# A change to a kernel

A Trainium2 kernel in raw Bass. Each change is traced through the code before it is run; then its result is given, and at the end why.

## The inputs

From the reference program:

~~~python
kernel_name = 'mk_decoder_postln_d1_seqx_r8_5a9664'
~~~

The reference program's inputs, by name, type and shape:

~~~text
x: float32 [64, 64, 128]
ctx_1024: float32 [64, 64, 128]
L0_attn_mask: bool [4, 256]
L0_attn_W_qk: float32 [128, 1024]
L0_attn_W_v: float32 [128, 128]
L0_attn_W_out: float32 [128, 128]
L0_attn_b_out: float32 [128]
L0_attn_conv: float32 [8, 21]
L0_xattn_w_igate: float32 [4, 384]
L0_xattn_b_igate: float32 [4]
L0_xattn_w_fgate: float32 [4, 384]
L0_xattn_b_fgate: float32 [4]
L0_xattn_ln_weight: float32 [128]
L0_ffn_shared_up: float32 [1, 128, 512]
L0_ffn_shared_down: float32 [1, 512, 128]
L0_ffn_routed_up: float32 [8, 128, 512]
L0_ffn_routed_down: float32 [8, 512, 128]
L0_ffn_router_w: float32 [128, 8]
~~~

## The kernel

This version passes the check below. Parts that the changes do not touch are left out, as marked.

~~~python
import concourse.bass as bass
from concourse import mybir
from contextlib import ExitStack
F32 = mybir.dt.float32
F32R = mybir.dt.float32r
BF16 = mybir.dt.bfloat16
I32 = mybir.dt.int32
ALU = mybir.AluOpType
ACT = mybir.ActivationFunctionType
AX = mybir.AxisListType
P = 128
B, S, D = 64, 64, 128
NT = B * S // P
GT = 4
NG = NT // GT
W = GT * P
H, DQ = 8, 64
DV = D // H
MAXPOS = 10
NH, DH = 4, 32
FF, E = 512, 8
FC = FF // P
FILL_TILES = 2 * NT + E
SLOT_TILES = FILL_TILES - 1
PAIRS = (8, 16, 24)
MATES = PAIRS[-1]
ALONE = SLOT_TILES - 2 * MATES
ENTRIES = MATES + ALONE
EARLY = 3 * NT // 4
# ... lines 30 to 36 stand in the diff
ROW = D + 2
GATE, DEST = D, D + 1
DUMP = 9
REG = B * S + P
NR = NG // 2
RT = 2 * GT
BIG = 1e30
LN_EPS = 1e-5
N_CONST, N_TABLES, N_MASK = 16, 26, 17
class Steps:
    def __init__(self, eng, sem):
        self.eng, self.sem, self.base, self.n = eng, sem, 0, 0
    def __call__(self, ins):
        self.n += 1
        ins.then_inc(self.sem, 1)
        self.eng.wait_ge(self.sem, self.base + self.n)
    def start(self, base):
        self.base, self.n = base, 0
def pause(eng, sem, value, passed):
    eng.wait_ge(sem, value)
    eng.sem_inc(passed, 1)
def spread(ap, shape):
    return ap.unsqueeze(len(shape) - 1).broadcast_to(shape)
def decoder_layer(nc, x, ctx_in, w_qk, w_v, w_out, b_out, conv, w_ig, b_ig, w_fg, b_fg, ln_w,
                  sh_up, sh_down, ro_up, ro_down, router_w, out):
    es = ExitStack()
    def sb(name, shape, dt=F32):
        return es.enter_context(nc.sbuf_tensor(name, shape, dt))
    def sem(name):
        return es.enter_context(nc.semaphore(name))
    pair = es.enter_context(nc.psum_tensor("pair", [P, 2, 512], F32))
    bank = [pair[:, n, :] for n in range(2)]
    bank += [es.enter_context(nc.psum_tensor(f"bank{n}", [P, 512], F32)) for n in range(2, 8)]
    x_tok = x.rearrange("(t a) s d -> (a s) t d", a=2)
    ctx_tok = ctx_in.rearrange("(t a) s d -> (a s) t d", a=2)
    out_tok = out.rearrange("(t a) s d -> (a s) t d", a=2)
    conv_pad = nc.dram_tensor("conv_pad", (H, P), F32, kind="Internal").ap()
    slots = nc.dram_tensor("slots", (E * REG + FILL_TILES * P, ROW), F32, kind="Internal").ap()
    routed = nc.dram_tensor("routed", (2 * B * S + DUMP * P, D), F32, kind="Internal").ap()
    tkr = sb("tkr", [P, NT, ROW])
    tok = tkr[:, :, 0:D]
    x2T = sb("x2T", [P, NT * P])
    total_in = sb("total_in", [P, NT, D])
    wup = sb("wup", [P, E * FF])
    wdn = sb("wdn", [P, E * FC * D])
    sup = sb("sup", [P, FF])
    sdn = sb("sdn", [P, FC, D])
    ident = sb("ident", [P, P])
# ... lines 85 to 96 left out
    bias = sb("bias", [P, H, S])
# ... lines 98 to 105 left out
    flip = sb("flip", [S, P])
    xT = sb("xT", [P, W])
    zbuf = sb("zbuf", [P, max(H * W, NT * ROW)])
    z = [a[:, 0:H * W].rearrange("p (h w) -> p h w", h=H) for a in (zbuf, wup)]
    tk1 = zbuf[:, 0:NT * ROW].rearrange("p (t r) -> p t r", r=ROW)
    prob = sb("prob", [P, GT, H * S])
# ... lines 112 to 121 left out
    stats = sb("stats", [P, GT, 6])
# ... lines 123 to 128 left out
    hankel = probT[0:S, :].rearrange("p (h s) -> p h s", h=H)
    xTp = [xT, x1T]
    cT = [sb(f"cT{n}", [P, W]) for n in range(2)]
    qblk = [sb(f"qblk{n}", [P, 2 * GT, NH, S]) for n in range(2)]
# ... lines 133 to 140 left out
    keep_s = sb("keep_s", [P, 2, S])
    drop_s = sb("drop_s", [P, 2, S])
    al = [sb(f"al{n}", [P, GT, 2, S]) for n in range(2)]
    onlymask = sb("onlymask", [P, 1])
    emul = sb("emul", [P, 1])
    rh = [sb(f"rh{n}", [P, 2, NH, S]) for n in range(2)]
# ... lines 147 to 150 left out
    decay = sb("decay", [P, 2, NH * S])
    cmat = sb("cmat", [P, 2, NH * S])
# ... lines 153 to 161 left out
    mvf = sb("mvf", [P, NT, 2])
    lnf = sb("lnf", [P, NT])
    rstdf = sb("rstdf", [P, NT])
    shift = sb("shift", [P, NT])
# ... lines 166 to 173 left out
    io_128 = sb("io_128", [1, NT])
    io_full = sb("io_full", [1, NT // 2])
    io_even = sb("io_even", [1, NT // 2])
# ... lines 177 to 182 left out
    slot = sb("slot", [P, 2, NT], I32)
# ... lines 184 to 186 left out
    gt = sb("gt", [1, E, NT])
    ntile = sb("ntile", [1, E])
    ctile = sb("ctile", [1, 2 * E])
    skip = sb("skip", [1, 2 * E])
    capf = sb("capf", [1, 2 * E + 1])
    used = sb("used", [1, E + 1])
    more = sb("more", [1, E])
    begin = sb("begin", [1, 2 * E + 1])
    left = sb("left", [1, 2 * E])
    step = sb("step", [1, 2 * E])
    tau0 = sb("tau0", [1, ALONE])
    free = vblk[0:1, :, :, :].rearrange("p t a d -> p (t a d)")
    tcmp = free[:, 0:ALONE * 2 * E].rearrange("p (n w) -> p n w", n=ALONE)
    tlate = sb("tlate", [1, ALONE])
    texp = sb("texp", [1, ALONE])
    texpi = sb("texpi", [1, ENTRIES], I32)
    toff = sb("toff", [1, ALONE])
    toffi = sb("toffi", [1, ENTRIES], I32)
    prefill = x2T[:, 0:DUMP * ROW].rearrange("p (b r) -> p b r", r=ROW)
    shT = [qblk[a][:, :, :, :].rearrange("p n h s -> p (n h s)").rearrange("p (c w) -> p c w", w=W) for a in range(2)]
    NX = 2 * NP
    xr = [zbuf[:, n * ROW:(n + 1) * ROW] for n in range(NX)]
    yr = [rh[0][:, :, :, :].rearrange("p a h s -> p (a h s)")[:, n * D:(n + 1) * D] for n in range(4)]
    xrT = cT[0][:, 0:2 * P].rearrange("p (a d) -> p a d", a=2)
    wst = [a[:, :, :].rearrange("p a b -> p (a b)") for a in (decay, cmat)]
    wst_hi, wst_lo = ([w[:, 4 * q:4 * q + 4, :].rearrange("p a b -> p (a b)") for q in range(2)] for w in (wq_hi, wq_lo))
    xp_hi, xp_lo = ([w[1][:, q * 2 * P:(q + 1) * 2 * P] for q in range(2)] for w in (xT_hi, xT_lo))
    x2_hi, x2_lo = ([w[:, 4 * n:4 * n + 4, :].rearrange("p a b -> p (a b)") for n in range(2)] for w in (wq_hi, wq_lo))
    sup_hi, sup_lo = xT_hi[0], xT_lo[0]
    hT = prob[:, 0:2, :]
    hTp = prob[:, :, :].rearrange("p (q b) (c a d) -> p q b c a d", q=2, c=2, a=2)
    y0, y1, fin = (a[:, :].rearrange("p (t d) -> p t d", d=D) for a in (wup, wdn, x2T))
    y0e = tkr[:, :, :].rearrange("p t r -> p (t r)")[:, 0:EARLY * D].rearrange("p (t d) -> p t d", d=D)
    names = """ld_tok ld_tok1 ld_wqk ld_conv ld_hank bias_ok qzero_ok ld_attn ld_small ld_gw ld_wup ld_wdn ld_sh cpad_ok
    const_p const_v wq_ok read_ok prep_ps gw_ok vsteps xT_ps xT_ok xhi_ok xlo_ok
    wqlo_ok z_ps z_ok s_ps v_ps v_ok logit_ok exp_ok pT_ps pT_ok av_ps o_ok oT_ps oT_ok pr_ps
    res_ok stat_ok mv_ok lnv_ok rstd_ok x1_ok asteps cs_ok x1T_ps x1T_ok cT_ps cT_ok g_ps
    vc_ps nrm_ok nsq_ok fabs_ok fexp_ok flog_ok igsteps rh_ok mrow_ok emx_ok floor_ok qblk_ok
    vals_ok vald_ok dd_ps decay_ok c_ok u_ps h_ok hsq_ok hva_ok hn_ok hln_ok hrs_ok res1_ok mv1_ok
    rstd1_ok x2_ok bsteps x2T_ps lg_ps lg_ok lmax_ok lexp_ok tokb_ok lnd_ok fl_ps hlw_ok
    tk_ok x2e_ok shift_ok rsteps hotb_ok rank_ps cum_ok slot_ok cnt_ok toff_ok iota_ok
    pre_ok mask_ok shu_ps sh_ok shd_ps shk_ps base_ok xr_ps xrT_ok up_ps wst_ok hT_ok y_ps y_ok passed_pool
    passed_dve keys_ok passed_pe mv2_ok rstd2_ok fina_ok find_ok tot_ps stored st_out early_ok wsa_ok""".split()
    s = {n: sem(n) for n in names}
    ld_xr = [sem(f"ld_xr{n}") for n in range(NP)]
    sc_y = [sem(f"sc_y{n}") for n in range(4)]
    ld_y = [sem(f"ld_y{n}") for n in range(EG)]
    scat = [sem(f"scat{n}") for n in range(NR)]
    al_ok = [sem(f"al_ok{k}") for k in range(GT)]
# ... lines 236 to 244 stand in the diff
        return len([n for n in range(g + 1) if A_TILES[n] < GT])
    def total(t):
        if t not in FIN:
            return total_in[:, t, :]
        b, k = FIN[t]
        return bank[b][:, k * D:(k + 1) * D]
    def x_bank(g):
        return bank[4 if g == 0 else 0]
    def places(r):
        return bank[5 if r < NR - 2 else 6][:, 264:264 + (RT + 1) * E]
    def up_bank(q, b):
        return bank[2 + 2 * q + b]
    BY_PE = [0, 5, 7]
    BY_DVE = [1, 2, 3, 4, 6]
    def c_bank(g):
        return bank[5 if g == 0 else 1]
    block = es.enter_context(nc.Block())
    @block.sync
    def _(sp):
        def load_x(g):
            r = slice(g * GT, g * GT + GT)
            if g > 1:
                sp.wait_ge(s["ld_tok"], 16 * (g - 1))
            sp.dma_start(tok[:, r, :], x_tok[:, r, :]).then_inc(s["ld_tok1" if g == 1 else "ld_tok"], 16)
        sp.dma_start(cin[:, :], conv).then_inc(s["ld_conv"], 16)
        load_x(0)
        sp.dma_start(wqk, w_qk).then_inc(s["ld_wqk"], 16)
        load_x(1)
        sp.dma_start(gw[0:NH, :], w_ig).then_inc(s["ld_gw"], 16)
        sp.dma_start(gw[NH:2 * NH, :], w_fg).then_inc(s["ld_gw"], 16)
        for dst, src in ((bi[:, :], bass.AP(tensor=b_ig.tensor, offset=0, ap=[[0, P // NH], [1, NH], [1, 1]])),
                         (bf[:, :], bass.AP(tensor=b_fg.tensor, offset=0, ap=[[0, 1], [0, P // NH], [1, NH]])),
                         (rw[:, :], router_w),
                         (lnw[:, :], bass.AP(tensor=ln_w.tensor, offset=0, ap=[[0, P], [1, D]]))):
            sp.dma_start(dst, src).then_inc(s["ld_small"], 16)
        sp.wait_ge(s["cpad_ok"], 3)
        sp.dma_start(conv_pad, cpad[:, :]).then_inc(s["stored"], 16)
        sp.wait_ge(s["stored"], 16)
        sp.dma_start(hankel, bass.AP(tensor=conv_pad.tensor, offset=0, ap=[[1, S], [P, H], [1, S]])).then_inc(s["ld_hank"], 16)
        for g in range(2, NG):
            load_x(g)
        sp.wait_ge(s["pre_ok"], 1)
        for n in range(FILL_TILES // DUMP):
            rows = slice(E * REG + n * DUMP * P, E * REG + (n + 1) * DUMP * P)
            if n > 0:
                sp.wait_ge(s["pr_ps"], 2 * n)
            sp.dma_start(slots[rows, :].rearrange("(b p) r -> p b r", p=P), prefill[:, :, :]).then_inc(s["st_out"], 16)
# ... lines 292 to 303 left out
        def second_copy(g):
            r = slice(g * GT, g * GT + GT)
# ... lines 306 to 309 left out
        def keys(g):
            sp.wait_ge(s["igsteps"], 4 * g + 3)
            for k in range(GT):
                r = slice(k * HR, k * HR + NH)
# ... lines 314 to 316 left out
        for g in range(2):
            keys(g + 1)
            context(g + 3)
        sp.wait_ge(s["iota_ok"], 1)
        sp.dma_start(wup[:, :].rearrange("p (e f) -> p e f", e=E), ro_up.rearrange("e h f -> h e f")).then_inc(s["ld_wup"], 16)
        for g in range(NG):
            second_copy(g)
            if g + 3 < NG:
                keys(g + 3)
            if g + 5 < NG:
                context(g + 5)
        def load_pair(p, m):
            row = sp.value_load(toffi[0:1, bass.ds(p, 1)], min_val=0, max_val=E * REG - 2 * P)
            both = zbuf[:, 2 * m * ROW:(2 * m + 2) * ROW].rearrange("p (a r) -> p a r", a=2)
            sp.dma_start(both, slots[bass.ds(row, 2 * P), :].rearrange("(a p) r -> p a r", p=P)).then_inc(ld_xr[m], 16)
        def pair_again(i, m):
            for n in (2 * m, 2 * m + 1):
                sp.wait_ge(sc_y[n % 4], 16 * (4 * i - 3 + n // 4))
            load_pair(i * NP + m, m)
        def pair_loop(lo, hi):
            with sp.Fori(lo, hi) as i:
                for m in range(NP):
                    pair_again(i, m)
        def load_alone(t):
            n = t % NX
            sp.wait_ge(sc_y[n % 4], 16 * ((t - NX) // 4 + 1))
            row = sp.value_load(toffi[0:1, t - MATES:t - MATES + 1], min_val=0, max_val=E * REG + (SLOT_TILES - 1) * P)
            sp.dma_start(xr[n][:, :], slots[bass.ds(row, P), :]).then_inc(ld_xr[n // 2], 16)
        sp.wait_ge(s["toff_ok"], 1)
        for b in range(NR // 2):
            sp.wait_ge(scat[b], 16 * 2 * RT)
        for m in range(NP):
            load_pair(m, m)
        sp.wait_ge(s["cnt_ok"], 1)
        for e in range(E):
            row = sp.value_load(padi[0:1, e:e + 1], min_val=0, max_val=E * REG - P)
            sp.dma_start(slots[bass.ds(row, P), :], slots[E * REG + e * P:E * REG + e * P + P, :]).then_inc(s["stored"], 16)
        sp.wait_ge(s["toff_ok"], 2)
        sp.wait_ge(scat[NR - 2], 16 * 2 * RT)
        pair_loop(PAIRS[0] // NP, PAIRS[1] // NP)
        sp.wait_ge(s["toff_ok"], 3)
        sp.wait_ge(scat[NR - 1], 16 * 2 * RT)
        sp.wait_ge(s["stored"], 16 * (1 + E))
        pair_loop(PAIRS[1] // NP, MATES // NP)
        sp.wait_ge(s["toff_ok"], 4)
        for t in range(2 * MATES, SLOT_TILES):
            load_alone(t)
# ... lines 364 to 371 stand in the diff
                sp.wait_ge(s["fina_ok"], a_done(g))
            if A_TILES[g] < GT:
                sp.wait_ge(s["find_ok"], d_done(g))
            sp.dma_start(out_tok[:, r, :], fin[:, r, :]).then_inc(s["stored"], 16)
        for n in range(4):
            sp.wait_ge(sc_y[n], 16 * len(range(n, FIRST_LATE, 4)))
        sp.wait_ge(s["base_ok"], NG)
        for g in range(EG):
# ... lines 380 to 392 stand in the diff
    def _(pool):
        st = Steps(pool, s["const_p"])
        def x_lo(g, q):
            pool.wait_ge(s["xhi_ok"], g + 1)
            if not isinstance(g, int) or g >= 2:
                pool.wait_ge(s["z_ps"], H * (g - 1))
            pool.wait_ge(s["xT_ok"], g + 1)
            pool.tensor_tensor(xT_lo[q][:, :], xTp[q][:, :], xT_hi[q][:, :], ALU.subtract).then_inc(s["xlo_ok"], 1)
        def bias_in(g):
            r = g4(g * GT) if not isinstance(g, int) else slice(g * GT, g * GT + GT)
            pool.wait_ge(s["ld_attn"], 16 * 3)
            pool.wait_ge(s["xT_ps"], g + 1)
            pool.tensor_tensor(tok[:, r, :], tok[:, r, :], bout[:, :].unsqueeze(1).broadcast_to([P, GT, D]), ALU.add)\
                .then_inc(s["tokb_ok"], 1)
        st(pool.memset(ident[:, :], 0.0))
        st(pool.affine_select(out=ident[:, :], in_=ident[:, :], compare_op=ALU.not_equal, fill=1.0,
                              base=0, pattern=[[-1, P]], channel_multiplier=1))
        st(pool.memset(flip[:, :], 0.0))
        st(pool.affine_select(out=flip[:, :].rearrange("p (a s) -> p a s", a=2), in_=flip[:, :].rearrange("p (a s) -> p a s", a=2),
                              compare_op=ALU.not_equal, fill=1.0, base=1 - S, pattern=[[0, 2], [1, S]], channel_multiplier=1))
        st(pool.memset(trib[:, :], 1.0))
        st(pool.affine_select(out=trib[:, :], in_=trib[:, :], compare_op=ALU.is_gt, fill=0.0, base=0,
                              pattern=[[1, P]], channel_multiplier=-1))
        st(pool.memset(cen[:, :], -1.0 / DH))
        for h in range(NH):
            v = cen[:, h * DH:(h + 1) * DH]
            st(pool.affine_select(out=v, in_=v, compare_op=ALU.is_ge, fill=0.0, base=-h * DH, pattern=[[0, DH]], channel_multiplier=1))
            st(pool.affine_select(out=v, in_=v, compare_op=ALU.is_ge, fill=0.0, base=(h + 1) * DH - 1, pattern=[[0, DH]], channel_multiplier=-1))
        st(pool.tensor_tensor(cen[:, :], cen[:, :], ident[:, :], ALU.add))
        st(pool.iota(io_e[:, :], [[-1, E]], base=E, channel_multiplier=0, allow_small_or_imprecise_dtypes=True))
        st(pool.iota(io_128[:, :], [[P, NT]], base=0, channel_multiplier=0, allow_small_or_imprecise_dtypes=True))
        st(pool.iota(io_reg[:, :], [[REG, E]], base=0, channel_multiplier=0, allow_small_or_imprecise_dtypes=True))
        st(pool.iota(io_full[:, :], [[2 * P, NT // 2]], base=2 * P - 1, channel_multiplier=0, allow_small_or_imprecise_dtypes=True))
        st(pool.iota(io_tau[:, :], [[1, ALONE]], base=0, channel_multiplier=0, allow_small_or_imprecise_dtypes=True))
        st(pool.iota(cum[:, 0, :], [[REG, E]], base=0, channel_multiplier=0, allow_small_or_imprecise_dtypes=True))
        st(pool.iota(tkr[:, :, :].bitcast(I32)[:, :, DEST], [[1, NT]], base=0, channel_multiplier=NT))
        bias_in(0)
        x_lo(1, 1)
        bias_in(1)
        st(pool.memset(prefill[:, :, :], 0.0))
        pool.iota(prefill[:, :, :].bitcast(I32)[:, :, DEST], [[P, DUMP]], base=2 * B * S,
                  channel_multiplier=1).then_inc(s["pre_ok"], 1)
        st(pool.iota(io_even[:, :], [[2 * P, NT // 2]], base=P, channel_multiplier=0, allow_small_or_imprecise_dtypes=True))
        st(pool.memset(regs[:, :], float(REG)))
        st(pool.memset(regs[:, E - 1:E], float((1 - E) * REG)))
        for q in range(2):
            pool.memset(qblk[q][:, :, :, :], 0.0).then_inc(s["qzero_ok"], 1)
# ... lines 440 to 455 left out
        for q in range(2):
            for k in range(GT):
                r = slice(k * HR, k * HR + 2 * NH)
# ... lines 459 to 545 left out
        pool.wait_ge(s["s_ps"], NT)
        pool.iota(tk1[:, :, :].bitcast(I32)[:, :, DEST], [[1, NT]], base=B * S, channel_multiplier=NT).then_inc(s["iota_ok"], 1)
# ... lines 548 to 579 left out
        def rows_out(t, n):
            pause(pool, s["y_ok"], t + 1, s["passed_pool"])
            pool.indirect_dma_start(routed, bass.IndirectOffsetOnAxis(ap=xr[n][:, :].bitcast(I32)[:, DEST:DEST + 1], axis=0),
                                    yr[n % 4][:, :], None).then_inc(sc_y[n % 4], 16)
        for t in range(2 * NX):
            rows_out(t, t % NX)
            if t % 2 == 0 and IN_LOOP + t // 2 < 2 * NT:
                scatter(IN_LOOP + t // 2)
        with pool.Fori(2, SLOT_TILES // NX) as i:
            for n in range(NX):
                rows_out(NX * i + n, n)
        for n in range(SLOT_TILES % NX):
            rows_out(SLOT_TILES - SLOT_TILES % NX + n, n)
    @block.scalar
    def _(act):
# ... lines 595 to 619 left out
        def v_evac(g, first):
# ... lines 621 to 623 left out
            for half in range(2):
                r = slice(half * S, half * S + S)
# ... lines 626 to 633 left out
        def queries(g, h):
            r = slice(h * DH, (h + 1) * DH)
            act.activation(qblk[g % 2][r, :, h, :], x_bank(g)[r, :].rearrange("p (n s) -> p n s", s=S),
# ... lines 637 to 843 left out
        act.preload_act_table_set("natural_log_exp_and_others")
        rsqrt_x(NG - 1)
        shared_gelu(3)
        x2_keep(NG - 1)
        x2_high(5)
        probabilities(NR - 1)
        for g in range(4, NG):
            shared_gelu(g)
            if g + 2 < NG:
                x2_high(g + 2)
        def gelu(t, n):
            act.wait_ge(s["up_ps"], t + 1)
            act.activation(hT[:, n % 2, :], bank[2 + n % 2][:, :], ACT.Gelu).then_inc(s["hT_ok"], 1)
        def w_high(p, q):
            e = act.value_load(texpi[0:1, bass.ds(p, 1)], min_val=0, max_val=E - 1)
            if not (isinstance(p, int) and p < 2):
                act.wait_ge(s["up_ps"], 2 * p - 2)
            act.activation(wst_hi[q], wup[:, bass.ds(e * FF, FF)], ACT.Copy).then_inc(s["wq_ok"], 1)
        def rows_high(p, q):
            act.wait_ge(s["xr_ps"], 2 * p + 2)
            act.activation(xp_hi[q], bank[q][:, 0:2 * P], ACT.Copy).then_inc(s["xhi_ok"], 1)
        def gelu_pair(p, q):
            for b in range(2):
                act.wait_ge(s["up_ps"], 2 * p + b + 1)
                act.activation(prob[:, 2 * q + b, :], up_bank(q, b)[:, :], ACT.Gelu).then_inc(s["hT_ok"], 1)
        def pair_step(p, q, more=True):
            rows_high(p, q)
            gelu_pair(p - 1, 1 - q)
            if more:
                w_high(p + 1, 1 - q)
        act.wait_ge(s["ld_wup"], 16)
        act.wait_ge(s["toff_ok"], 3)
        w_high(0, 0)
        rows_high(0, 0)
        w_high(1, 1)
        for p in range(1, NP):
            pair_step(p, p % 2)
        for p in range(NP, MATES):
            pair_step(p, p % 2, more=p + 1 < MATES)
        gelu_pair(MATES - 1, (MATES - 1) % 2)
        def w_copy(t, n):
            e = act.value_load(texpi[0:1, t - MATES:t - MATES + 1], min_val=0, max_val=E - 1)
            act.wait_ge(s["up_ps"], t - 1)
            act.activation(wst[n % 2], wup[:, bass.ds(e * FF, FF)], ACT.Copy).then_inc(s["wsa_ok"], 1)
        for t in range(2 * MATES, SLOT_TILES):
            gelu(t, t % 2)
            if BY_ACT <= t + 2 < SLOT_TILES:
# ... lines 891 to 915 stand in the diff
        def warm(n):
            for _ in range(n):
                mm(bank[4][:, 0:P], ident[:, :], ident[:, :], start=True, stop=True)
        def filler(b, n):
            for _ in range(n):
                mm(bank[b][:, 0:P], ident[:, :], ident[:, :], start=True, stop=True)
        def x_turn(g):
            if g == 0:
                pe.wait_ge(s["ld_tok"], 16)
            if g == 1:
                pe.wait_ge(s["ld_tok1"], 16)
                pe.wait_ge(s["xT_ok"], 1)
            if g >= 2:
                pe.wait_ge(s["ld_tok"], 16 * g)
                pe.wait_ge(s["v_ok"], 2 * (g - 1))
            for k in range(GT):
                m = pe.transpose(bank[7][:, k * P:(k + 1) * P], tok[:, g * GT + k, :], ident[:, :])
            m.then_inc(s["xT_ps"], 1)
        def z_mm(g, h):
            xh, xl = xT_hi[g % 2], xT_lo[g % 2]
            if h == 0:
                pe.wait_ge(s["xlo_ok"], g + 1)
            if g > 0 or h >= 2:
                pe.wait_ge(s["z_ok"], H * g + h - 1)
            mm(bank[4 + h % 2][:, :], wq_hi[:, h, :], xh[:, :], start=True, stop=False)
            mm(bank[4 + h % 2][:, :], wq_lo[:, h, :], xh[:, :], start=False, stop=False)
            mm(bank[4 + h % 2][:, :], wq_hi[:, h, :], xl[:, :], start=False, stop=True).then_inc(s["z_ps"], 1)
        def proj(g, k):
            pe.wait_ge(s["oT_ok"], GT * g + k + 1)
            mm(bank[2 + k % 2][:, 264:264 + D], oT[:, :], wo[:, :], start=True, stop=True).then_inc(s["pr_ps"], 1)
        def out_turn(g, k):
            pe.wait_ge(s["o_ok"], GT * g + k + 1)
            pe.transpose(bank[2 + k % 2][:, 136:136 + P], o[:, :], ident[:, :]).then_inc(s["oT_ps"], 1)
        def scores(g, k):
            if k == 0:
                pe.wait_ge(s["z_ok"], H * g + H)
            if g > 0 or k > 0:
                pe.wait_ge(s["read_ok"], GT * g + k)
            zg = z[g % 2]
            for c in range(H // 2):
                for e in range(2):
                    for a in range(2):
                        r, t = slice(e * DQ, (e + 1) * DQ), slice(k * P + a * S, k * P + a * S + S)
                        m = mm(bank[e][a * S:(a + 1) * S, c * S:(c + 1) * S], zg[r, c, t], zg[r, H // 2 + c, t],
                               start=True, stop=True)
            m.then_inc(s["s_ps"], 1)
        def values(g):
            pe.wait_ge(s["xT_ok"], min(g + 2, NG))
            for k in range(GT):
                for a in range(2):
                    for half in range(2):
                        m = mm(bank[7][half * S:(half + 1) * S, k * P + a * 64:k * P + a * 64 + 64],
                               xTp[g % 2][:, k * P + a * S:k * P + a * S + S],
# ... lines 969 to 977 left out
        def heads(g, k):
# ... lines 979 to 982 left out
            for j in range(4):
                for a in range(2):
                    m = mm(bank[2 + k % 2][a * S:(a + 1) * S, j * 34:j * 34 + 34],
                           probT[:, j * P + a * S:j * P + a * S + S],
# ... lines 987 to 1105 left out
        pe.wait_ge(s["read_ok"], NT)
# ... lines 1107 to 1114 left out
        def floors(g):
            pause(pe, s["emx_ok"], g + 1, s["passed_pe"])
            pe.transpose(bank[7][:, 2 * P:3 * P], emx[:, :], ident[:, :]).then_inc(s["fl_ps"], 1)
        def qk(g, k):
# ... lines 1119 to 1129 left out
            for a in range(2):
                mm(bk[a * S:(a + 1) * S, 0:256], cT[q][:, k * P + a * S:k * P + a * S + S],
                   qblk[q][:, 2 * k + a, :, :], start=True, stop=True)
            for a in range(2):
                m = mm(bk[a * S:(a + 1) * S, 256:512], al[q][:, k, a, :], rh[q][:, a, :, :], start=True, stop=True)
            m.then_inc(s["dd_ps"], 1)
        def av(g, k):
# ... lines 1137 to 1146 left out
            pause(pe, s["c_ok"], GT * g + k + 1, s["passed_pe"])
            for h in range(NH):
                for a in range(2):
                    r = slice(a * S, (a + 1) * S)
                    c = (k % 2) * 132 + h * 33
                    m = mm(bank[5 + k // 2][r, c:c + 33], cmat[r, k % 2, h * S:(h + 1) * S],
# ... lines 1153 to 1182 left out
        def sh_up_mm(g, chunks=range(FC)):
            for c in chunks:
# ... lines 1185 to 1188 left out
                u, f = bank[SH_BANK[c]][:, :], slice(c * P, (c + 1) * P)
# ... lines 1190 to 1192 left out
        def group_b(g):
# ... lines 1194 to 1233 left out
            if g == NG - 1:
                pe.wait_ge(s["c_ok"], NT - 1)
# ... lines 1236 to 1240 left out
        pe.wait_ge(s["res_ok"], NT + GT)
# ... lines 1242 to 1252 left out
        pe.wait_ge(s["c_ok"], NT)
# ... lines 1254 to 1273 left out
        def loads(t):
            m = t % NX // 2
            return len(range(m, MATES, NP)) + len([u for u in range(2 * MATES, min(t + 2, SLOT_TILES)) if u % NX // 2 == m])
# ... lines 1277 to 1301 left out
        def turn_pair(p, m, i):
            pe.wait_ge(ld_xr[m], 16 * (i + 1))
            for a in range(2):
                if a == 0 and not (isinstance(p, int) and p < 2):
                    pe.wait_ge(s["xrT_ok"], 2 * p - 2)
                pe.transpose(bank[m % 2][:, a * P:(a + 1) * P], xr[2 * m + a][:, 0:D], ident[:, :]).then_inc(s["xr_ps"], 1)
        def up_pair(p, q):
            pe.wait_ge(s["wst_ok"], 2 * p + 2)
            pe.wait_ge(s["xrT_ok"], 2 * p + 2)
            for c in range(FC):
                b, k = c // 2, slice(c * P, (c + 1) * P)
                if c % 2 == 0 and not (isinstance(p, int) and p < 2):
                    pe.wait_ge(s["hT_ok"], 2 * p - 3 + b)
                u = up_bank(q, b)[:, (c % 2) * 2 * P:(c % 2 + 1) * 2 * P]
                mm(u, wst_hi[q][:, k], xp_hi[q], start=True, stop=False)
                mm(u, wst_lo[q][:, k], xp_hi[q], start=False, stop=False)
                m = mm(u, wst_hi[q][:, k], xp_lo[q], start=False, stop=True)
                if c % 2 == 1:
                    m.then_inc(s["up_ps"], 1)
        def down_pair(p, q):
            e = expert(p)
            pe.wait_ge(s["hT_ok"], 2 * p + 2)
            for a in range(2):
                if not (isinstance(p, int) and p == 0):
                    pe.wait_ge(s["y_ok"], 2 * p + a - 1)
                for c in range(FC):
                    m = mm(bank[6 + a][:, 0:D], hTp[:, q, c // 2, c % 2, a, :],
                           wdn[:, bass.ds(e * (FC * D) + c * D, D)], start=(c == 0), stop=(c == FC - 1))
                m.then_inc(s["y_ps"], 1)
        def pair_step(p, m, i):
            if not (isinstance(p, int) and p < 2):
                turn_pair(p, m, i)
            if not (isinstance(p, int) and p < 1):
                up_pair(p - 1, (m - 1) % 2)
            if not (isinstance(p, int) and p < 2):
                down_pair(p - 2, m % 2)
        def early_sums(g):
            r, to = slice(g * GT, g * GT + GT), bank[FIN[g * GT][0]][:, :]
            mm(to, ident[:, :], total_in[:, r, :], start=True, stop=False)
            pe.wait_ge(ld_y[g], 32)
            mm(to, ident[:, :], y0e[:, r, :], start=False, stop=False)
            mm(to, ident[:, :], fin[:, r, :], start=False, stop=True).then_inc(s["tot_ps"], 1)
        def late_part(q):
            t = EARLY + 2 * q
            return slice(t, t + 2), bank[FIN[t][0]][:, 0:2 * D]
        def base_in(q):
            r, to = late_part(q)
# ... lines 1349 to 1355 stand in the diff
        pe.wait_ge(s["sh_ok"], FC * (NG - 1) + 2)
        turn_pair(0, 0, 0)
        turn_pair(1, 1, 0)
        sh_down_mm(NG - 1)
        pe.wait_ge(s["ld_wdn"], 16)
        for p in range(NP):
            pair_step(p, p, 0)
        pe.wait_ge(s["toff_ok"], 3)
        with pe.Fori(PAIRS[0] // NP, MATES // NP) as i:
            for m in range(NP):
                pair_step(i * NP + m, m, i)
        pe.wait_ge(s["toff_ok"], 4)
        first = 2 * MATES
        turn(first)
        up_pair(MATES - 1, (MATES - 1) % 2)
        down_pair(MATES - 2, (MATES - 2) % 2)
        turn(first + 1)
        up(first, first)
        down_pair(MATES - 1, (MATES - 1) % 2)
        for t in range(first + 2, SLOT_TILES):
            turn(t)
            up(t - 1, t - 1)
            down(t - 2, t - 2)
        up(SLOT_TILES - 1, SLOT_TILES - 1)
        down(SLOT_TILES - 2, SLOT_TILES - 2)
        down(SLOT_TILES - 1, SLOT_TILES - 1)
        pe.wait_ge(s["base_ok"], NG)
        pe.wait_ge(s["hT_ok"], SLOT_TILES)
        for g in range(BY_DVE_SUMS, EG):
            early_sums(g)
        pe.wait_ge(s["xrT_ok"], SLOT_TILES)
        for q in range(2 * (NG - EG)):
            base_in(q)
        pe.wait_ge(s["y_ok"], SLOT_TILES)
        filler(6, 8)
        for q in range(2 * (NG - EG)):
            sums(q)
    @block.vector
    def _(dve):
        tt, tsc, stt = dve.tensor_tensor, dve.tensor_scalar, dve.scalar_tensor_tensor
        dve.sem_inc(s["res_ok"], GT)
        dve.sem_inc(s["pT_ok"], 1)
        st = Steps(dve, s["vsteps"])
        dve.wait_ge(s["ld_conv"], 16)
        lo = S - 1 - MAXPOS
        nn = 2 * MAXPOS + 1
        dve.tensor_copy(cpad[:, lo:lo + nn], cin[:, :]).then_inc(s["cpad_ok"], 1)
        dve.tensor_copy(cpad[:, 0:lo], cin[:, 0:1].broadcast_to([H, lo])).then_inc(s["cpad_ok"], 1)
        dve.tensor_copy(cpad[:, lo + nn:P], cin[:, nn - 1:nn].broadcast_to([H, P - lo - nn])).then_inc(s["cpad_ok"], 1)
# ... lines 1405 to 1408 left out
        st(dve.memset(vblk[0:S, :, 0, DV:DV + 1], 1.0))
        st(dve.memset(vblk[S:P, :, 1, DV:DV + 1], 1.0))
# ... lines 1411 to 1447 left out
        def scores(g, k, st):
# ... lines 1449 to 1454 left out
            tt(p3, p3, spread(negmax[:, k, :], [P, H, S]), ALU.subtract).then_inc(s["logit_ok"], 1)
# ... lines 1456 to 1461 left out
        def residual(g, k):
# ... lines 1463 to 1467 left out
            dve.bn_stats(stats[:, k, :], res[:, k, :]).then_inc(s["stat_ok"], 1)
            pause(dve, s["stat_ok"], GT * g + k + 1, s["passed_dve"])
            dve.bn_aggr(mv[:, k, :], stats[:, k, :]).then_inc(s["mv_ok"], 1)
# ... lines 1471 to 1496 left out
        def first_keys():
            for k in range(GT):
                r = slice(k * HR, k * HR + NH)
# ... lines 1500 to 1553 left out
        def logits_out(g):
            if g >= 2 and g % 2 == 0:
                dve.wait_ge(s["hotb_ok"], g // 2)
            pause(dve, s["lg_ps"], g + 1, s["passed_dve"])
# ... lines 1558 to 1571 left out
        def moments_b(g):
            for k in range(GT):
                m = dve.bn_stats(stats[:, k, :], res[:, k, :])
            m.then_inc(s["lnd_ok"], 1)
            pause(dve, s["lnd_ok"], g + 1, s["passed_dve"])
            for k in range(GT):
                dve.bn_aggr(mv[:, k, :], stats[:, k, :]).then_inc(s["mv1_ok"], 1)
# ... lines 1579 to 1605 left out
        def route_gates(b):
            c = slice(b * RT, b * RT + RT)
# ... lines 1608 to 1621 left out
        def table(lo, n, tau, unit, lists):
            w = lists * E
            tiles, to = [1, n, w], slice(lo, lo + n)
# ... lines 1625 to 1666 left out
        def two_lists(n, lo, count, unit):
# ... lines 1668 to 1673 left out
            table(lo, count, tau0, unit, 2)
# ... lines 1675 to 1693 left out
        def base(g):
            dve.wait_ge(s["shd_ps"], g + 1)
            r = slice(g * GT, g * GT + GT)
# ... lines 1697 to 1807 left out
        def x_out(t, n):
            dve.wait_ge(s["xr_ps"], t + 1)
            dve.tensor_copy(xrT[:, n % 2, :], bank[n % 2][:, 0:P]).then_inc(s["xrT_ok"], 1)
        def w_out(t, n):
            e = dve.value_load(texpi[0:1, bass.ds(t - MATES, 1)], min_val=0, max_val=E - 1)
            if t >= 2 * MATES + 2:
                pause(dve, s["up_ps"], t - 1, s["passed_dve"])
            dve.tensor_copy(wst[n % 2], wup[:, bass.ds(e * FF, FF)]).then_inc(s["wst_ok"], 1)
        def y_out(t, n, times):
            dve.wait_ge(s["y_ps"], t + 1)
            if not (isinstance(t, int) and t < 4):
                dve.wait_ge(sc_y[n % 4], 16 * times)
            tsc(yr[n % 4][:, :], bank[6 + n % 2][:, 0:D], xr[n % NX][:, GATE:GATE + 1], None,
                ALU.mult).then_inc(s["y_ok"], 1)
        def w_low(p, q):
            e = dve.value_load(texpi[0:1, bass.ds(p, 1)], min_val=0, max_val=E - 1)
            pause(dve, s["wq_ok"], 5 + p, s["passed_dve"])
            tt(wst_lo[q], wup[:, bass.ds(e * FF, FF)], wst_hi[q], ALU.subtract).then_inc(s["wst_ok"], 2)
        def rows_low(p, q):
            dve.wait_ge(s["xhi_ok"], 2 * NG + 2 + p)
            tt(xp_lo[q], bank[q][:, 0:2 * P], xp_hi[q], ALU.subtract).then_inc(s["xrT_ok"], 2)
        def pair_step(p, m, i):
            known = isinstance(p, int)
            rows_low(p, m % 2)
            if not known or p >= 2:
                t, n = 2 * p - 4, 2 * m - 4
                y_out(t, n, t // 4 if known else 4 * i + n // 4)
            if not known or p >= 1 and p + 1 < MATES:
                w_low(p + 1, (m + 1) % 2)
            if known and p + 1 == MATES:
                w_out(2 * MATES, 0)
            if not known or p >= 2:
                y_out(t + 1, n + 1, (t + 1) // 4 if known else 4 * i + (n + 1) // 4)
        dve.wait_ge(s["ld_wup"], 16)
        w_low(0, 0)
        rows_low(0, 0)
        w_low(1, 1)
        base(7)
        for p in range(1, NP):
            pair_step(p, p, 0)
        for p in range(NP, MATES):
            pair_step(p, p % NP, p // NP)
        first = 2 * MATES
        x_out(first, first)
        y_out(first - 4, first - 4, (first - 4) // 4)
        w_out(first + 1, first + 1)
        y_out(first - 3, first - 3, (first - 3) // 4)
# ... lines 1855 to 1871 stand in the diff
                m = dve.bn_stats(stats[:, 2 * (q % 2) + k, :], total(2 * q + k))
            m.then_inc(s["stat_ok"], 1)
        def early_mean(q):
# ... lines 1875 to 1925 stand in the diff
        'L0_xattn_w_igate', 'L0_xattn_b_igate', 'L0_xattn_w_fgate', 'L0_xattn_b_fgate', 'L0_xattn_ln_weight',
        'L0_ffn_shared_up', 'L0_ffn_shared_down', 'L0_ffn_routed_up', 'L0_ffn_routed_down', 'L0_ffn_router_w']
def kernel(**inputs):
    import numpy as _np
    import concourse.bacc as _bacc
    from concourse import mybir as _mybir
    from concourse.bass_utils import run_bass_kernel_spmd as _run
    nc = _bacc.Bacc("TRN2", target_bir_lowering=False, num_devices=1)
    arrays, args = {}, []
    for name in _INS:
        a = _np.ascontiguousarray(inputs[name])
        arrays[f"in_{name}"] = a
        args.append(nc.dram_tensor(f"in_{name}", a.shape, _mybir.dt.from_np(a.dtype), kind="ExternalInput").ap())
    out = nc.dram_tensor("out_x", (64, 64, 128), _mybir.dt.float32, kind="ExternalOutput").ap()
    decoder_layer(nc, *args, out)
    r = _run(nc, [arrays], core_ids=[0])
    return r.results[0]["out_x"]
~~~

## The check

Each version is built for the chip and then run in the instruction-level simulator with its race detector on. The run must end, and the outputs must be finite and agree with the reference within bounds. A version can fail by a data race, a semaphore race, a deadlock, NaN or inf, wrong values, a read of memory that it has not written, or a refusal by the build. The simulator fills memory that was never written with NaN and refuses most reads of bytes that still belong to an earlier tile. The race detector takes semaphore waits and drains, with what follows from them, as order. Queue order serves between TensorE's matmuls and transposes, except in the row-tile case below; on another engine it does not order a compute instruction's write after an earlier compute instruction's read, whatever the distance. It also counts as data races, when nothing orders them, two engines on one PSUM bank and 32-partition quadrant, reads included; two matmuls from different row tiles of one tiling mode into one bank and quadrant; and two Pool instructions in which different Q7 cores both read or both write the same 16 partitions, the cores being counted from each operand's start partition. A wait on an engine's compute instruction covers its earlier compute instructions. Most reads of SBUF or PSUM bytes last written under another tensor's name are refused, padding included.

## Change 1, to the kernel above

~~~diff
--- before.py
+++ after.py
@@ -30,7 +30,7 @@
 EG = EARLY // GT
 FIRST_LATE = 2 * MATES + E
 BY_ACT = FIRST_LATE + 2
-BY_DVE_SUMS = EG - 2
+BY_DVE_SUMS = EG - 1
 NP = 8
 IN_B = 21
 IN_LOOP = IN_B + 32
@@ -236,9 +236,11 @@
     def g4(t):
         return bass.ds(t, GT)
     SH_BANK = [0, 1, 7, 3]
-    FIN = {t: (2 + (t // GT) % 2, t % GT) for t in range(BY_DVE_SUMS * GT, EARLY)}
+    FIN = {t: (2, t % GT) for t in range(BY_DVE_SUMS * GT, EARLY)}
     FIN.update({t: ((4, 5, 0, 1)[(t - EARLY) // 2], t % 2) for t in range(EARLY, NT)})
-    A_TILES = [4, 4, 0, 0, 4, 0, 4, 2]
+    A_TILES = [4, 4, 0, 0, 4, 0, 3, 2]
+    def expert_rows(k, g):
+        return routed[k * B * S:(k + 1) * B * S, :].rearrange("(p t) d -> p t d", t=NT)[:, g * GT:g * GT + GT, :]
     def a_done(g):
         return len([n for n in range(g + 1) if A_TILES[n] > 0])
     def d_done(g):
@@ -364,8 +366,7 @@
         def sums_in(g, first, second):
             r = slice(g * GT, g * GT + GT)
             for k, y in enumerate((first, second)):
-                sp.dma_start(y[:, r, :], routed[k * B * S:(k + 1) * B * S, :].rearrange("(p t) d -> p t d", t=NT)[:, r, :])\
-                    .then_inc(ld_y[g % EG], 16)
+                sp.dma_start(y[:, r, :], expert_rows(k, g)).then_inc(ld_y[g], 16)
         def result_out(g):
             r = slice(g * GT, g * GT + GT)
             if A_TILES[g] > 0:
@@ -380,13 +381,12 @@
             if g >= 3:
                 sp.wait_ge(ld_y[g - 3], 32)
             sums_in(g, y0e, fin)
-        for g in (2, 0):
-            result_out(g)
+        result_out(2)
         for n in range(4):
             sp.wait_ge(sc_y[n], 16 * len(range(n, SLOT_TILES, 4)))
         for g in range(EG, NG):
-            sums_in(g, y0, y1)
-        for g in (3, 1, 5, 4, 6, 7):
+            sp.dma_start(y0[:, g * GT:g * GT + GT, :], expert_rows(0, g)).then_inc(ld_y[g - EG], 16)
+        for g in (0, 3, 1, 5, 4, 6, 7):
             result_out(g)
         sp.wait_ge(s["stored"], 16 * (1 + E + NG))
     @block.gpsimd
@@ -891,25 +891,33 @@
                 w_copy(t + 2, t)
         act.preload_act_table_set("natural_log_exp_and_others")
         def last_rstd(n, lo, hi):
-            r = slice(lo * GT, hi * GT)
-            act.wait_ge(s["mv2_ok"], GT * hi)
+            r = slice(lo, hi)
+            act.wait_ge(s["mv2_ok"], hi)
             act.activation(lnf[:, r], mvf[:, r, 1], ACT.Ln, bias=eps[:, 0:1]).then_inc(s["lnv_ok"], 1)
             act.wait_ge(s["lnv_ok"], 2 * NG + n + 1)
             act.activation(rstdf[:, r], lnf[:, r], ACT.Exp, scale=-0.5).then_inc(s["rstd2_ok"], 1)
-        def last_act(g, shifts):
+        def last_act(lo, hi, shifts):
             act.wait_ge(s["shift_ok"], shifts)
-            for t in range(g * GT, g * GT + A_TILES[g]):
+            for t in range(lo, hi):
                 m = act.activation(fin[:, t, :], total(t), ACT.Identity, scale=rstdf[:, t:t + 1], bias=shift[:, t:t + 1])
-            m.then_inc(s["fina_ok"], 1)
-        last_rstd(0, 0, EG - 2)
-        last_act(0, 1)
-        last_act(1, 1)
-        last_rstd(1, EG - 2, EG)
-        last_act(EG - 2, 2)
-        last_rstd(2, EG, EG + 1)
-        last_act(EG, 3)
-        last_rstd(3, EG + 1, NG)
-        last_act(NG - 1, 4)
+            return m
+        def group_act(g, shifts):
+            last_act(g * GT, g * GT + A_TILES[g], shifts).then_inc(s["fina_ok"], 1)
+        last_rstd(0, 0, (EG - 2) * GT)
+        group_act(0, 1)
+        group_act(1, 1)
+        for n in range(4):
+            act.wait_ge(sc_y[n], 16 * len(range(n, SLOT_TILES, 4)))
+        for g in range(EG, NG):
+            act.dma_start(y1[:, g * GT:g * GT + GT, :], expert_rows(1, g)).then_inc(ld_y[g - EG], 16)
+        last_rstd(1, (EG - 2) * GT, EARLY)
+        group_act(EG - 2, 2)
+        last_rstd(2, EARLY, EARLY + GT)
+        last_act(EARLY, EARLY + 2, 3)
+        last_rstd(3, EARLY + GT, EARLY + GT + 2)
+        last_act(EARLY + 2, EARLY + A_TILES[EG], 3).then_inc(s["fina_ok"], 1)
+        last_rstd(4, EARLY + GT + 2, NT)
+        group_act(NG - 1, 4)
     @block.tensor
     def _(pe):
         mm = pe.matmul
@@ -1349,7 +1357,7 @@
             mm(to, ident[:, :], total_in[:, r, :], start=True, stop=False, skip_group_check=True)
         def sums(q):
             r, to = late_part(q)
-            pe.wait_ge(ld_y[q // 2], 64)
+            pe.wait_ge(ld_y[q // 2], 32 + 32)
             mm(to, ident[:, :], y0[:, r, :], start=False, stop=False, skip_group_check=True)
             mm(to, ident[:, :], y1[:, r, :], start=False, stop=True, skip_group_check=True).then_inc(s["tot_ps"], 1)
         pe.wait_ge(s["toff_ok"], 1)
@@ -1855,17 +1863,18 @@
         x_out(first + 1, first + 1)
         y_out(first - 2, first - 2, (first - 2) // 4)
         y_out(first - 1, first - 1, (first - 1) // 4)
+        in_loop = 2 * BY_DVE_SUMS - 2
         def early_add(q):
             if q % 2 == 0:
                 dve.wait_ge(ld_y[q // 2], 32)
             r = slice(2 * q, 2 * q + 2)
             tt(y0e[:, r, :], y0e[:, r, :], fin[:, r, :], ALU.add).then_inc(s["early_ok"], 1)
         def early_total(q):
-            dve.wait_ge(s["early_ok"], 2 * q + 1)
+            dve.wait_ge(s["early_ok"], 2 * q + 1 if q < in_loop else in_loop + q + 1)
             r = slice(2 * q, 2 * q + 2)
             tt(total_in[:, r, :], y0e[:, r, :], total_in[:, r, :], ALU.add).then_inc(s["early_ok"], 1)
         def early_stats(q):
-            dve.wait_ge(s["early_ok"], 2 * q + 2)
+            dve.wait_ge(s["early_ok"], 2 * q + 2 if q < in_loop else in_loop + q + 3)
             if q >= 2:
                 dve.wait_ge(s["mv2_ok"], 2 * (q - 1))
             for k in range(2):
@@ -1875,51 +1884,60 @@
             dve.wait_ge(s["stat_ok"], NT + q + 1)
             for k in range(2):
                 dve.bn_aggr(mvf[:, 2 * q + k, :], stats[:, 2 * (q % 2) + k, :]).then_inc(s["mv2_ok"], 1)
-        first_sum = SLOT_TILES - 2 * BY_DVE_SUMS
+        first_sum = SLOT_TILES - in_loop
         for t in range(first + 2, SLOT_TILES):
             if t < BY_ACT:
                 w_out(t, t)
             x_out(t, t)
             q = t - first_sum
-            if 0 <= q < 2 * BY_DVE_SUMS:
+            if 0 <= q < in_loop:
                 early_add(q)
-            if 0 <= q - 1 < 2 * BY_DVE_SUMS:
+            if 0 <= q - 1 < in_loop:
                 early_mean(q - 1)
             y_out(t - 2, t - 2, (t - 2) // 4)
-            if 0 <= q < 2 * BY_DVE_SUMS:
+            if 0 <= q < in_loop:
                 early_total(q)
                 early_stats(q)
-        early_mean(2 * BY_DVE_SUMS - 1)
+        early_mean(in_loop - 1)
         y_out(SLOT_TILES - 2, SLOT_TILES - 2, (SLOT_TILES - 2) // 4)
+        early_add(in_loop)
+        early_add(in_loop + 1)
         y_out(SLOT_TILES - 1, SLOT_TILES - 1, (SLOT_TILES - 1) // 4)
-        def statistics(g):
-            dve.wait_ge(s["tot_ps"], g - BY_DVE_SUMS + 1 if g < EG else 2 + 2 * (g - EG) + 2)
-            dve.wait_ge(s["mv2_ok"], GT * g)
-            for k in range(GT):
-                m = dve.bn_stats(stats[:, k, :], total(g * GT + k))
+        def statistics(n, lo, hi, sums):
+            dve.wait_ge(s["tot_ps"], sums)
+            dve.wait_ge(s["mv2_ok"], lo - lo % GT)
+            for t in range(lo, hi):
+                m = dve.bn_stats(stats[:, t % GT, :], total(t))
             m.then_inc(s["stat_ok"], 1)
-            pause(dve, s["stat_ok"], NT + BY_DVE_SUMS + g + 1, s["passed_dve"])
-            for k in range(GT):
-                dve.bn_aggr(mvf[:, g * GT + k, :], stats[:, k, :]).then_inc(s["mv2_ok"], 1)
+            pause(dve, s["stat_ok"], NT + 2 * BY_DVE_SUMS + n + 1, s["passed_dve"])
+            for t in range(lo, hi):
+                dve.bn_aggr(mvf[:, t, :], stats[:, t % GT, :]).then_inc(s["mv2_ok"], 1)
         def shifts(n, lo, hi):
-            r = slice(lo * GT, hi * GT)
+            r = slice(lo, hi)
             dve.wait_ge(s["rstd2_ok"], n + 1)
             stt(shift[:, r], mvf[:, r, 0], -1.0, rstdf[:, r], ALU.mult, ALU.mult).then_inc(s["shift_ok"], 1)
         def rest(g):
             for t in range(g * GT + A_TILES[g], g * GT + GT):
                 m = tsc(fin[:, t, :], total(t), mvf[:, t, 0:1], rstdf[:, t:t + 1], ALU.subtract, ALU.mult)
             m.then_inc(s["find_ok"], 1)
-        shifts(0, 0, EG - 2)
+        shifts(0, 0, (EG - 2) * GT)
         rest(2)
         rest(3)
-        statistics(EG - 2)
-        statistics(EG - 1)
-        shifts(1, EG - 2, EG)
+        for q in range(in_loop, 2 * BY_DVE_SUMS):
+            early_total(q)
+        for q in range(in_loop, 2 * BY_DVE_SUMS):
+            early_stats(q)
+            early_mean(q)
+        statistics(0, BY_DVE_SUMS * GT, EARLY, 1)
+        shifts(1, (EG - 2) * GT, EARLY)
         rest(EG - 1)
-        statistics(EG)
-        shifts(2, EG, EG + 1)
-        statistics(NG - 1)
-        shifts(3, EG + 1, NG)
+        statistics(1, EARLY, EARLY + GT, 3)
+        shifts(2, EARLY, EARLY + GT)
+        statistics(2, EARLY + GT, EARLY + GT + 2, 4)
+        rest(EG)
+        statistics(3, EARLY + GT + 2, NT, 5)
+        shifts(3, EARLY + GT, EARLY + GT + 2)
+        dve.wait_ge(s["rstd2_ok"], 5)
         rest(NG - 1)
     es.close()
 _INS = ['x', 'ctx_1024', 'L0_attn_W_qk', 'L0_attn_W_v', 'L0_attn_W_out', 'L0_attn_b_out', 'L0_attn_conv',
~~~

### Trace

1. The diff, hunk by hunk.
 - `BY_DVE_SUMS` goes from EG-2 = 4 to EG-1 = 5 (EARLY = 24, EG = 6).
 - `FIN` puts tiles 20..23 in bank 2. Tiles 16..19 leave PSUM, and tiles 24..31 stay in banks 4, 5, 0, 1, two per bank. `A_TILES[6]` goes from 4 to 3. `expert_rows` is new.
 - `sums_in` uses `ld_y[g]`.
 - SP keeps only `result_out(2)` before the late loads and loads only y0 (wup) late. `result_out(0)` moves after them.
 - ACT: `last_rstd` and `last_act` now take tile bounds. ACT waits on `sc_y` and issues the y1 (wdn) loads. There are five `last_rstd` calls, and group 6 is split.
 - PE: `64` is written as `32 + 32`.
 - DVE: `in_loop` = 8, early sums 8 and 9 come after the loop, `statistics` takes tile bounds, and the tail is reordered with `rest(EG)` added.

2. Late loads and `ld_y`. Semaphores 0 and 1 receive 32 from the early loads, 16 from SP and 16 from ACT, which is 64 in all, so `wait_ge(ld_y[q // 2], 32 + 32)` needs every increment. Could an ACT increment meet an earlier wait for 32? ACT first waits for all 71 scatters (18, 18, 18 and 17 on the four `sc_y`). The last scatter needs `y_out(70)`, and `early_add(0)`, `early_add(2)` and `early_add(8)` precede it. SP's waits on `ld_y[0]` and `ld_y[1]` precede `sums_in(3)` and `sums_in(4)`, whose data `early_add(6)` and `early_add(8)` await. All are ordered ahead of ACT's increments.

3. Are the wdn bytes free when ACT loads y1? They are read by `down` on PE. `y_out(70)` waits `y_ps` 71, then comes `y_ok`, then the scatter, then `sc_y`, so the full `sc_y` wait covers those reads. The same wait covers the routed rows being read. The Trainium skill counts a DMA issued from ACT as HWDGE, and this is a plain copy, so the operand and engine are legal.

4. `early_ok` values. In the loop q = 0 makes 1 then 2, q = 4 makes 9 then 10, and q = 7 ends at 16. `early_add(8)` and `early_add(9)` make 17 and 18. `early_total(8)` waits 8+8+1 = 17 and makes 19; `early_total(9)` waits 18 and makes 20. `early_stats(8)` waits 8+8+3 = 19, and q = 9 waits 20. Each wait names its producer. Tiles 16..19 are outside `FIN`, so `total` gives total_in, the tensor that `early_total` writes.

5. `stats` slots and `mv2_ok`. `early_stats(8)` reuses slots 0,1 and waits 14, which is the count after q = 6; q = 9 waits 16, after q = 7. `early_mean(9)` ends at 20. `statistics(0, 20, 24, 1)` waits 20 and ends at 24. `statistics(1, 24, 28, 3)` waits 24 and ends at 28. `statistics(2, 28, 30, 4)` waits 28, uses slots 0,1, and ends at 30. `statistics(3, 30, 32, 5)` waits 30-2 = 28 and uses slots 2,3, last read by `statistics(1)`. It ends at 32. `stat_ok` is 32+10 after ten early sums, so n = 0 waits 43, which is right.

6. `tot_ps`: `early_sums(5)` makes 1, then the four `sums` make 2..5. The needs 1, 3, 4 and 5 match group 5, tiles 24..27, 28..29 and 30..31.

7. Is there a cycle between ACT and DVE? `last_rstd` 0..4 need `mv2_ok` 16, 24, 28, 30, 32 and give `rstd2_ok` 1..5. `shifts(0..3)` need 1..4 and give `shift_ok` 1..4. `last_act(24, 26, 3)` needs `shifts(2)`, which needs only `last_rstd(2)`. `last_rstd(3)` needs `statistics(2)`, which follows `shifts(2)` and has no wait on ACT. `rest(7)` sits behind `wait_ge(s["rstd2_ok"], 5)`. ACT's `sc_y` waits need only DVE and Pool work that comes before ACT's tail. SP's `result_out(2)` needs `rest(2)`, which follows `shifts(0)`. No cycle appears.

8. Output counts. `fina_ok` comes from groups 0, 1, 4, 6, 7 (1..5) and `find_ok` from 2, 3, 5, 6, 7 (1..5). With `A_TILES = [4,4,0,0,4,0,3,2]`, `a_done(6)` = 4 and `d_done(6)` = 4. The final increment of group 6 on ACT covers its earlier tiles 24, 25.

9. PSUM readers in the tail. Group 7: ACT takes tiles 28, 29 in bank 0 and DVE takes 30, 31 in bank 1, so `rest(7)` and `group_act(7)` share no bank. Group 4 reads total_in, and group 5 is DVE alone in bank 2.
 Group 6: `A_TILES[6]` = 3, so ACT takes 24, 25 (bank 4) and 26 (bank 5: (26-24)//2 = 1), while `rest(EG)` on DVE takes 27 (also (27-24)//2 = 1, bank 5). Both span all 128 partitions, ACT at columns 0..127 by k*D for even k = 26%2 = 0, and DVE at 128..255. Disjoint columns do not help: the Trainium skill's PSUM page states that two engines on one bank and quadrant at once collide, reads against reads included.

10. Does something order those two reads? First direction, DVE before ACT: ACT's read of tile 26 is behind `last_rstd(3)`, which waits `mv2_ok` 30, and behind `shift_ok` 3. The thirtieth `mv2_ok` comes from the second `bn_aggr` of `statistics(2)`. `rest(EG)` is issued after that instruction, so 30 does not cover it. The next `mv2_ok` increments, which would cover it, are 31 and 32 in `statistics(3)`, and ACT waits for those only in `last_rstd(4)`, after tile 26 has been issued.
 Other direction, ACT before DVE: between `statistics(2)` and `rest(EG)` DVE has no wait. Its next wait on ACT, `rstd2_ok` 4, is in `shifts(3)`, later still, and `last_rstd(3)` precedes the tile 26 read anyway. `find_ok` and `fina_ok` are read by SP alone.
 Both reads start from the same event, `mv2_ok` 30, and no chain joins them. ACT's Ln and Exp make a later start likely, but that is timing and no semaphore. Under the old `A_TILES[6]` = 4, ACT read all of bank 5 and `rest(EG)` was not called.

11. Remaining places. In the same window ACT's tiles 24, 25 use bank 4, while DVE uses bank 0 in `statistics(2)` and bank 5 in `rest(EG)`, so there is no overlap. PE's `sums` 2 and 3 write banks 0 and 1, which DVE reads only after `tot_ps` 4 and 5. fin of group 4 is written by ACT after `shift_ok` 2, which covers `early_add(8)` and `early_add(9)`. fin of group 5 is written after `tot_ps` 1, which covers PE's read of it.

12. Weighing. The counts, loads and waits hold, and no deadlock or wrong operand shows. One fault stands: ScalarE reads tile 26 and VectorE reads tile 27 in bank 5, on all four quadrants, with nothing between them. It needs no special data, since the code issues both reads on every run. The forecast is that the race detector reports a PSUM bank conflict between `last_act(EARLY + 2, EARLY + A_TILES[EG], 3)` and `rest(EG)`.

Verdict before the run: it fails with a data race (chance of passing: 6 in 100).

### Result

The version failed with a data race.

~~~text
PsumBankConflict: PSUM bank conflict (core 0): Activation READ(bank5) and the earlier DVE READ(bank5) both use PSUM bank 5, partitions 0-31, and nothing orders them: the earlier instruction is DVE instruction #997 and engine Activation is only synchronized with DVE instructions through #996.
Prior Instruction I-11243 : DVE TensorScalarPtr out=[dt.float32@x2T_set+3456:[[4096, 128], [1, 128]]] in=[dt.float32@bank5_set+128:[[512, 128], [1, 128]], dt.float32@mvf_set+54:[[64, 128], [1, 1]], dt.float32@rstdf_set+27:[[32, 128], [1, 1]]] op0=AluOpType.subtract reverse0=False op1=AluOpType.mult reverse1=False apply_transpose=False is_tensor_scalar_addr=False is_scalar_tensor_tensor=False is_tensor_tensor_scan=False negate_second_output=False  update:S[find_ok]++1
Current Instruction I-3603 : ACT Activation wait:S[shift_ok]>=3 out=[dt.float32@x2T_set+3328:[[4096, 128], [1, 128]]] in=[dt.float32@bank5_set:[[512, 128], [1, 128]], dt.float32@shift_set+26:[[32, 128], [1, 1]], dt.float32@rstdf_set+26:[[32, 128], [1, 1]], 0] func=ActivationFunctionType.Identity  update:S[fina_ok]++1
~~~

## Trying a fix

Step 10 found this. Activation's tile 26 read, waiting `shift_ok` 3, meets DVE instruction #997, tile 27 in `rest(EG)`, in bank 5; coverage ends at #996. Only `find_ok` marks #997, fourth after groups 2, 3 and 5, so ACT must await `d_done(EG)` = 4, keeping the split.

~~~diff
--- before.py
+++ after.py
@@ -916,4 +916,5 @@
         last_act(EARLY, EARLY + 2, 3)
         last_rstd(3, EARLY + GT, EARLY + GT + 2)
+        act.wait_ge(s["find_ok"], d_done(EG))
         last_act(EARLY + 2, EARLY + A_TILES[EG], 3).then_inc(s["fina_ok"], 1)
         last_rstd(4, EARLY + GT + 2, NT)
~~~

The new wait puts tile 26's bank 5 read after DVE's tile 27 read. It cannot close a cycle: `rest(EG)` needs only ACT work up to `last_rstd(2)`. The fifth `find_ok` increment is behind `rstd2_ok` 5, which ACT gives after this wait, so no semaphore race appears. Banks 4, 0 and 1 keep separate or ordered readers. The remaining risk is a fault that the stopped run had not reached, such as one in the late loads or group 7. Chance of passing: 92 in 100.

The patched version passed the check.

The pass confirms that the wait for `find_ok` 4 orders the two reads without a deadlock or a new race; the patched version was not run on a chip. It cures the fault and keeps the 3-to-1 split, but gives up the overlap of tile 26 with tile 27. "ACT must await `d_done(EG)`" is too strong: `mv2_ok` 31 would cover `rest(EG)` too, and giving one engine both tiles would need no wait.

## Why change 1 failed

The deciding rule is in the Trainium skill's PSUM page: two engines on one bank and 32-partition quadrant need an order, reads and disjoint columns included. Before the change, `A_TILES[6]` = 4 left all of group 6 to ACT.

A run on a chip can come out wrong. That page measures ScalarE-read against VectorE-read raising `PSUM_COLLISION`, with colliding reads mostly wrong. Whether these two would overlap in time was not run.

The trace in hindsight. The forecast was right and its cause is the real one: step 9 found the shared bank, and step 10 decided it by placing `rest(EG)` just after the thirtieth `mv2_ok`.

One phrase in step 10 is false: "Both reads start from the same event, `mv2_ok` 30". Only ACT waits for 30. DVE reaches `rest(EG)` by issue order, and its last `mv2_ok` wait is 28, in `statistics(2, ...)`. The conclusion stands without it. Step 7 is also too narrow: the `sc_y` waits need PE's `down` and SP's early loads as well as DVE and Pool work, and `statistics(2)` rests through `tot_ps` 4 on ACT's own y1 loads. All of these are issued earlier, so its finding of no cycle holds.

The recounted scatters (71), `early_ok`, `stat_ok` 43, `tot_ps` and the done counts agree with the code. Since the patched version keeps the new loads, early sums and five-part tail, its pass also supports the closings of steps 2 to 8.

To carry over. When a change splits the tail of a group between ScalarE and VectorE, map each tile to its PSUM bank. If the split falls inside a bank and both parts use the same 32-partition quadrant, look for a wait, in one direction or the other, that covers the other engine's last read itself, not only the instruction just before it.
